# A change to a kernel

A Trainium2 kernel in raw Bass. Each change is traced through the code before it is run; then its result is given, and at the end why.

## The inputs

From the reference program:

~~~python
kernel_name = 'mk_vit_tower_cls_d1_tok_img1024_r4_720e75'
~~~

The reference program's inputs, by name, type and shape:

~~~text
x: float32 [32, 3, 96, 96]
cls_tok: float32 [1, 1, 256]
L0_tok_W: float32 [256, 768]
L0_tok_b: float32 [256]
L0_tok_pos_embd: float32 [1, 36, 256]
L0_attn_Wq: float32 [256, 256]
L0_attn_Wk: float32 [256, 256]
L0_attn_Wv: float32 [256, 256]
L0_attn_Wo: float32 [256, 256]
L0_attn_Wg1: float32 [256, 16]
L0_attn_Wg2: float32 [16, 256]
L0_attn_ln_w: float32 [256]
L0_attn_ln_b: float32 [256]
L0_ffn_gate_weight: float32 [32, 256]
L0_ffn_gate_bias: float32 [32]
L0_ffn_w_gate: float32 [32, 256, 128]
L0_ffn_w_up: float32 [32, 256, 128]
L0_ffn_w_down: float32 [32, 128, 256]
L0_ffn_shared_w_gate: float32 [256, 128]
L0_ffn_shared_w_up: float32 [256, 128]
L0_ffn_shared_w_down: float32 [128, 256]
L0_ffn_anchor_w_gate: float32 [16, 256, 64]
L0_ffn_anchor_w_up: float32 [16, 256, 64]
L0_ffn_anchor_w_down: float32 [16, 64, 256]
~~~

## The kernel

This version passes the check below. Parts that the changes do not touch are left out, as marked.

~~~python
from contextlib import ExitStack
import numpy as np
import concourse.bass as bass
from concourse import mybir
F32 = mybir.dt.float32
I32 = mybir.dt.int32
U32 = mybir.dt.uint32
ALU = mybir.AluOpType
ACT = mybir.ActivationFunctionType
AX = mybir.AxisListType
P = 128
D = 256
KC = D // P
IMAGES, PATCHES = 32, 36
SEQ = PATCHES + 1
TOKENS = IMAGES * SEQ
PC = 3 * 16 * 16 // P
HEADS, HD = 16, 16
TT = 3 * SEQ
TP = 112
TILES = [TT] * (IMAGES // 3) + [IMAGES % 3 * SEQ]
NT = len(TILES)
BLOCKS = [[0, 1, 2, 3], [4, 5, 6, 7], [8, 9, 10]]
BT = 4 * TT
EPS = 1e-5
EXPERTS, GROUPS, TOPK = 32, 4, 6
GE = EXPERTS // GROUPS
ANCHORS = 16
LISTS = EXPERTS + ANCHORS
CHOICES = TOPK + 1
ROUTED_SCALE, ANCHOR_ALPHA = 0.2, 0.1
HIDDEN, ANCHOR_HIDDEN = P, P // 2
UP_COLS, ANCHOR_UP_COLS = KC * 2 * HIDDEN, KC * 2 * ANCHOR_HIDDEN
WX, ANCHOR_WX = UP_COLS + D, ANCHOR_UP_COLS + D
W_COLS = EXPERTS * WX + ANCHORS * ANCHOR_WX
LIST_ROWS = TOKENS
DUMMY_ROW = LISTS * LIST_ROWS
ROW = D + LISTS + 1
ROUTED_TILES = (TOKENS * TOPK + EXPERTS * (P - 1)) // P
ANCHOR_TILES = (TOKENS + ANCHORS * (P - 1)) // P
XT = ROUTED_TILES + ANCHOR_TILES
CH = 4
FILL_ROW = NT * TP
SUM_ROWS = 11 * P
EARLY_COLS = 23276
PIECES = [(0, 4), (4, 8), (8, 10), (10, NT)]
assert FILL_ROW + P <= SUM_ROWS
TABLE_AFTER = 8
BIG = 3.0e38
assert CH == 4 and XT % CH == 0
def cols(t):
    return (t % 4) * TT
def build(nc, pt, wt, posr, brow, wqkv, wo, wg1, wg2, lnwb, gwt, gbias, sgu, sd, wx,
          ident_c, cmask_c, hmask_c, cs_c, before_c, small_c, out):
    with ExitStack() as ctx:
        def sb(name, shape, dt=F32):
            return ctx.enter_context(nc.sbuf_tensor(name, shape, dt))
        def sem(name):
            return ctx.enter_context(nc.semaphore(name))
        W = sb("W", [P, W_COLS])
        taken = [W_COLS - EARLY_COLS]
        late = [taken[0]]
        def early(shape):
            n = int(np.prod(shape))
            v = W[:, taken[0]:taken[0] + n]
            taken[0] += n
            assert taken[0] <= W_COLS
            if len(shape) == 2:
                return v.rearrange("p (a b) -> p a b", b=shape[1])
            if len(shape) == 3:
                return v.rearrange("p (a b c) -> p a b c", b=shape[1], c=shape[2])
            return v
        patches = early([2, PC, BT])
        w_patch = early([PC, D])
        posb = early([D])[0:TT]
        brow_sb = early([D])[0:TT]
# ... lines 77 to 104 left out
        before = sb("before", [P, P])
        ones = sb("ones", [P, P])
        small = sb("small", [P, 3 * LISTS + 16 + 2])
        iota_l, base0, tri4, pcol = (small[:, 0:LISTS], small[:, LISTS:2 * LISTS],
                                     small[:, 2 * LISTS:2 * LISTS + 16], small[:, 2 * LISTS + 16:2 * LISTS + 17])
        w_start = small[:, 2 * LISTS + 17:3 * LISTS + 17]
        h = sb("h", [P, NT, D])
        xrow = sb("xrow", [P, NT, ROW])
        xrow_i = xrow[:, :, :].bitcast(I32)
        x2T = sb("x2T", [P, KC, TOKENS])
        g1T = sb("g1T", [HD, 2, TT])
        e_sb = sb("e_sb", [P, 2 * HEADS * TT])
        energy = e_sb[:, :].rearrange("p (u h t) -> p u h t", u=2, h=HEADS)
        stats = sb("stats", [P, 4, 6])
        mv = sb("mv", [P, 2, 4, 2])
        nwt = sb("nwt", [P, 4, 4])
        nwt_i = nwt[:, :, :].bitcast(I32)
        sig = sb("sig", [P, 4, EXPERTS])
        sc = sb("sc", [P, 4, EXPERTS])
        top8 = sb("top8", [P, 4 * GROUPS, 8])
        gs = sb("gs", [P, 3, 4 * GROUPS])
        cmp = sb("cmp", [P, 2, 4, GROUPS, GROUPS])
        tv = sb("tv", [P, 4, 8])
        ti = sb("ti", [P, 4, 8], U32)
        ai = sb("ai", [P, 4], U32)
        idx = sb("idx", [P, 4, CHOICES])
        chosen = sb("chosen", [P, 4, LISTS])
        base = sb("base", [P, LISTS])
        rnk = sb("rnk", [P, LISTS])
        slot_f = sb("slot_f", [P, CHOICES])
        slot = sb("slot", [P, NT, CHOICES], I32)
        wsum = sb("wsum", [P, 2, 4])
        cnt_i = sb("cnt_i", [P, LISTS], I32)
        tabf = sb("tabf", [P, 6, LISTS])
        tcol = sb("tcol", [P, 8])
        table = sb("table", [1, 3, P], I32)
        fresh, dups = (v[:, :, :].rearrange("p k e -> p (k e)") for v in (sig, sc))
        padrow = sb("padrow", [P, ROW])
        padrow_i = padrow[:, :].bitcast(I32)
        at = [0]
        def later(n):
            v = e_sb[:, at[0]:at[0] + n]
            at[0] += n
            assert at[0] <= 2 * HEADS * TT
            return v
        G = later(4 * ROW).rearrange("p (u r) -> p u r", u=4)
        GT = later(2 * D).rearrange("p (u k s) -> p u k s", u=2, k=KC)
        S = later(2 * P).rearrange("p (u s) -> p u s", u=2)
        H = later(2 * P).rearrange("p (u s) -> p u s", u=2)
        HT = later(2 * P).rearrange("p (u s) -> p u s", u=2)
        UPW = sb("UPW", [P, 2, UP_COLS])
        Y = later(4 * D).rearrange("p (u s) -> p u s", u=4)
        G_i = G.bitcast(I32)
        wcol = sb("wcol", [P, XT])
        tok_of = sb("tok_of", [P, XT], I32)
        tok = sb("tok", [P, CH], I32)
        sums = W[0:TP, 0:CH * NT * D].rearrange("p (c t d) -> p c t d", c=CH, t=NT)
        B = [ctx.enter_context(nc.psum_tensor(f"B{i}", [P, 512], F32)) for i in range(8)]
        rows_d = nc.dram_tensor("rows_d", [DUMMY_ROW + P, ROW], F32).ap()
        sums_d = [nc.dram_tensor(f"sums{c}_d", [SUM_ROWS, D], F32).ap() for c in range(CH)]
        ld = {n: sem(f"ld_{n}") for n in ("patch1", "patch2", "first", "consts", "rest", "lists", "late0", "late1", "late2")}
        chunk = [sem(f"chunk{c}") for c in range(PC)]
        h_emb, xn_ok, xnT_ok = sem("h_emb"), sem("xn_ok"), sem("xnT_ok")
        emb_ps, xnT_ps, qk_ps, v_ps = sem("emb_ps"), sem("xnT_ps"), sem("qk_ps"), sem("v_ps")
        qk_ok, v_ok, g1_ps, g1_ok = sem("qk_ok"), sem("v_ok"), sem("g1_ps"), sem("g1_ok")
        gate_ps, gate_ok, rope_ok = sem("gate_ps"), sem("gate_ok"), sem("rope_ok")
        qkT_ps, qh_ok, kT_ok, qkT_ok = sem("qkT_ps"), sem("qh_ok"), sem("kT_ok"), sem("qkT_ok")
        en_ps, en_ok, av_ps, og_ok = sem("en_ps"), sem("en_ok"), sem("av_ps"), sem("og_ok")
        yn_ok, ynT_ps, ynT_ok, wo_ps, h2_ok = sem("yn_ok"), sem("ynT_ps"), sem("ynT_ok"), sem("wo_ps"), sem("h2_ok")
        x2_ok, x2T_ps, x2T_ok = sem("x2_ok"), sem("x2T_ps"), sem("x2T_ok")
        rt_ps, rt_ok, ch_ok, ch_done, rank_ps, slot_ok = (sem("rt_ps"), sem("rt_ok"), sem("ch_ok"), sem("ch_done"), sem("rank_ps"), sem("slot_ok"))
        dchain, ln_ok = sem("dchain"), sem("ln_ok")
        ini, ini_d = sem("ini"), sem("ini_d")
        scat, scat_anchor, empty = sem("scat"), sem("scat_anchor"), sem("empty")
        cols_ok, table_ps, table_ok = sem("cols_ok"), sem("table_ps"), sem("table_ok")
        sgu_ps, ssilu_ok, sh_ok, shT_ps, shT_ok, sd_ps, hs_ok = (
            sem("sgu_ps"), sem("ssilu_ok"), sem("sh_ok"), sem("shT_ps"), sem("shT_ok"), sem("sd_ps"), sem("hs_ok"))
        g_ld = [sem(f"g_ld{u}") for u in range(4)]
        T_ps, gt_ok, U_ps, silu_ok, H_ok, upw_ok, D_ps, Y_ok = (
            sem("T_ps"), sem("gt_ok"), sem("U_ps"), sem("silu_ok"), sem("H_ok"), sem("upw_ok"), sem("D_ps"), sem("Y_ok"))
        added = [sem(f"added{c}") for c in range(CH)]
        meta_ok = sem("meta_ok")
        fin_ld = [(sem(f"fin_ld{q}a"), sem(f"fin_ld{q}b")) for q in range(len(PIECES))]
        fin_ok, fin_pair, out_st = sem("fin_ok"), sem("fin_pair"), sem("out_st")
        block = ctx.enter_context(nc.Block())
        def group_wait(eng, s, n):
            if n > 0:
                eng.wait_ge(s, n)
        def is_anchor(i, anchor):
            return i >= ROUTED_TILES if isinstance(i, int) else anchor
        def groups(eng, body):
            def straight(lo, hi):
                for i in range(lo, hi):
                    body(i, i, i >= ROUTED_TILES)
            def loop(lo, hi, anchor):
                with eng.Fori(lo // 4, hi // 4) as j:
                    for u in range(4):
                        body(4 * j + u, u + 4, anchor)
            last_routed = (ROUTED_TILES - 2) // 4 * 4
            first_anchor = -(-(ROUTED_TILES + 2) // 4) * 4
            straight(0, 4)
            loop(4, last_routed, False)
            straight(last_routed, first_anchor)
            loop(first_anchor, XT - 4, True)
            straight(XT - 4, XT)
        def entry(engine, q, i, top):
            return nc.values_load(table[0:1, q, bass.ds(i, 1)], engines=(engine,), min_val=0, max_val=top,
                                  skip_runtime_bounds_check_because="the table is computed within these bounds")
        def load_chunk(eng, c):
            eng.dma_start(w_patch[:, c, :], wt[:, c, :]).then_inc(chunk[c], 16)
            eng.dma_start(patches[:, 0, c, :], pt[:, c, 0:BT]).then_inc(chunk[c], 16)
        EMBED_BANK = [0, 1, 2, 3]
        EMBED_BANK_LATER = [7, 6, 7, 6]
        def up_bank(t):
            return B[(6 if t < 4 else 4) + t % 2]
        @block.sync
        def _(sp):
            def load_patches(b):
                n = sum(TILES[t] for t in BLOCKS[b])
                sp.dma_start(patches[:, b % 2, :, 0:n], pt[:, :, b * BT:b * BT + n]).then_inc(ld[f"patch{b}"], 16)
            for c in range(0, PC, 2):
                load_chunk(sp, c)
            for dst, src in ((posb, posr), (brow_sb, brow)):
                sp.dma_start(dst[:, :], src).then_inc(ld["first"], 16)
            for dst, src in ((ident, ident_c), (small, small_c)):
                sp.dma_start(dst[:, :], src).then_inc(ld["consts"], 16)
            sp.dma_start(w_qkv[:, :, :], wqkv).then_inc(ld["consts"], 16)
            sp.dma_start(cossin[:, :, :], cs_c).then_inc(ld["consts"], 16)
            for dst, src in ((causal, cmask_c), (hmask, hmask_c), (before, before_c), (w_g2, wg2), (bias_rt, gbias),
                             (w_sd, sd)):
                sp.dma_start(dst[:, :], src).then_inc(ld["rest"], 16)
            for dst, src in ((w_o, wo), (w_g1, wg1), (ln_wb, lnwb), (w_route, gwt), (w_sgu, sgu)):
                sp.dma_start(dst[:, :, :], src).then_inc(ld["rest"], 16)
            load_patches(1)
            sp.wait_ge(ini, 4)
            sp.dma_start(rows_d[0:DUMMY_ROW, :].rearrange("(l r) n -> r l n", r=LIST_ROWS)[0:P, :, :],
                         padrow[:, :].unsqueeze(1).to_broadcast([P, LISTS, ROW])).then_inc(empty, 16)
            sp.dma_start(W[:, 0:late[0]], wx[:, 0:late[0]]).then_inc(ld["lists"], 16)
            for c in range(CH):
                sp.dma_start(sums_d[c].rearrange("(a p) n -> p a n", p=P),
                             padrow[:, 0:D].unsqueeze(1).to_broadcast([P, SUM_ROWS // P, D])).then_inc(ini_d, 16)
            sp.dma_start(rows_d[DUMMY_ROW:DUMMY_ROW + P, :], padrow[:, :]).then_inc(ini_d, 16)
            sp.wait_ge(emb_ps, len(BLOCKS[0]))
            load_patches(2)
            def load_late(part):
                lo, hi = late[part], late[part + 1]
                sp.dma_start(W[:, lo:hi], wx[:, lo:hi]).then_inc(ld[f"late{part}"], 16)
            sp.wait_ge(h_emb, NT)
            load_late(0)
            sp.wait_ge(og_ok, NT)
            load_late(1)
            sp.wait_ge(slot_ok, NT)
            load_late(2)
# ... lines 258 to 260 left out
            def load_rows(i, u, anchor):
                if isinstance(i, int) and i == ROUTED_TILES:
                    sp.wait_ge(scat_anchor, 16 * NT)
                if not isinstance(i, int) or i >= 4:
                    sp.wait_ge(T_ps, i - 3)
                    sp.wait_ge(meta_ok, i - 3)
                else:
                    sp.wait_ge(en_ok, 4 * NT)
                row = entry(mybir.EngineType.SP, 1, i, DUMMY_ROW)
                sp.dma_start(G[:, u % 4, :], rows_d[bass.ds(row, P), :]).then_inc(g_ld[u % 4], 16)
# ... lines 271 to 284 left out
        def _(pool):
# ... lines 286 to 291 left out
            pool.wait_ge(ini, 4)
            pool.wait_ge(ld["rest"], 16 * 11)
            def split_heads(t):
                n = TILES[t]
                pool.wait_ge(qkT_ok, t + 1)
                if t >= 2:
                    pool.wait_ge(en_ps, 4 * (t - 1))
                for k in range(KC):
                    pool.tensor_tensor(q_heads[:, t % 2, 8 * k:8 * k + 8, 0:n],
                                       qT[:, t % 2, k, 0:n].unsqueeze(1).to_broadcast([P, 8, n]),
                                       hmask[:, :].unsqueeze(2).to_broadcast([P, 8, n]), ALU.mult).then_inc(qh_ok, 1)
            def scatter(t, choices, done):
                n = TILES[t]
                for j in choices:
                    pool.indirect_dma_start(rows_d, bass.IndirectOffsetOnAxis(ap=slot[0:n, t, j:j + 1], axis=0),
                                            xrow[0:n, t, :], None).then_inc(done, 16)
            for b, tiles in enumerate(BLOCKS):
                for t in tiles:
                    split_heads(t)
                if b == 1:
                    pool.wait_ge(empty, 16)
                if b:
                    for t in BLOCKS[b - 1]:
                        pool.wait_ge(slot_ok, t + 1)
                        scatter(t, range(TOPK), scat)
                        scatter(t, [TOPK], scat_anchor)
            for t in BLOCKS[-1]:
                pool.wait_ge(slot_ok, t + 1)
                scatter(t, range(TOPK), scat)
            for t in BLOCKS[-1]:
                scatter(t, [TOPK], scat_anchor)
            def add_rows(i, u, anchor):
                c = u % CH
                pool.wait_ge(Y_ok, i + 1)
                pool.nop(nofuse=True)
                pool.indirect_dma_start(sums_d[c], bass.IndirectOffsetOnAxis(ap=tok[:, c:c + 1], axis=0),
                                        Y[:, c, :], None, compute_op=ALU.add).then_inc(added[c], 16)
            groups(pool, add_rows)
            for q, (lo, hi) in enumerate(PIECES):
                pool.wait_ge(fin_ld[q][1], 16 * 2)
                pool.tensor_tensor(sums[:, 2, lo:hi, :], sums[:, 2, lo:hi, :], sums[:, 3, lo:hi, :],
                                   ALU.add).then_inc(fin_pair, 1)
        @block.tensor
        def _(pe):
            def out_project(t):
                n = TILES[t]
                pe.wait_ge(ynT_ok, t + 1)
                if t >= 2:
                    pe.wait_ge(h2_ok, t - 1)
                for k in range(KC):
                    m = pe.matmul(B[4 + t % 2][0:n, 0:D], ynT[:, t % 2, k, 0:n], w_o[:, k, :],
                                  start=k == 0, stop=k == KC - 1)
                m.then_inc(wo_ps, 1)
            def route(t):
                n, r = TILES[t], t * TT
                pe.wait_ge(x2T_ok, t + 1)
                if t >= 2:
                    pe.wait_ge(rt_ok, t - 1)
                for k in range(KC):
                    m = pe.matmul(B[t % 2][0:n, 0:EXPERTS], x2T[:, k, r:r + n], w_route[:, k, :],
                                  start=k == 0, stop=k == KC - 1)
                m.then_inc(rt_ps, 1)
            def rank(t):
                n, at = TILES[t], t % 4 * P
                pe.wait_ge(ch_ok, t + 1)
                pe.matmul(B[7][0:n, at:at + LISTS], before[0:n, 0:n], chosen[0:n, t % 4, :], start=True, stop=True)
                pe.matmul(B[7][:, at + LISTS:at + 2 * LISTS], ones[0:n, :], chosen[0:n, t % 4, :],
                          start=True, stop=True).then_inc(rank_ps, 1)
            def embed(t, bank):
                n, b = TILES[t], t // 4
                pe.wait_ge(ld[f"patch{b}"], 16)
                for c in range(PC):
                    m = pe.matmul(B[bank][0:n, 0:D], patches[:, b % 2, c, cols(t):cols(t) + n], w_patch[:, c, :],
                                  start=c == 0, stop=c == PC - 1)
                m.then_inc(emb_ps, 1)
            def transpose2(bank, src, n, done):
                for k in range(KC):
                    m = pe.transpose(bank[:, k * TT:k * TT + n], src[0:n, k * P:(k + 1) * P], ident[0:n, 0:n])
                m.then_inc(done, 1)
            def project(t):
                n = TILES[t]
                for ps, lo, hi, done in ((B[4 + t % 2], 0, 2 * D, qk_ps), (B[6 + t % 2], 2 * D, 3 * D, v_ps)):
                    for k in range(KC):
                        m = pe.matmul(ps[0:n, 0:hi - lo], xnT[:, k, cols(t):cols(t) + n], w_qkv[:, k, lo:hi],
                                      start=k == 0, stop=k == KC - 1)
                    m.then_inc(done, 1)
                if t >= 2:
                    pe.wait_ge(gate_ok, t - 1)
                for k in range(KC):
                    m = pe.matmul(B[t % 2][0:HD, D:D + n], w_g1[:, k, :], xnT[:, k, cols(t):cols(t) + n],
                                  start=k == 0, stop=k == KC - 1)
                m.then_inc(g1_ps, 1)
            def gate(t):
                n = TILES[t]
                pe.wait_ge(g1_ok, t + 1)
                if t >= 2:
                    pe.wait_ge(gate_ok, t - 1)
                pe.matmul(B[t % 2][0:n, 0:D], g1T[:, t % 2, 0:n], w_g2[:, :], start=True, stop=True).then_inc(gate_ps, 1)
            def qk_transpose(t):
                n = TILES[t]
                pe.wait_ge(rope_ok, t + 1)
                if t >= 2:
                    pe.wait_ge(qkT_ok, t - 1)
                for k in range(2 * KC):
                    m = pe.transpose(B[2 + t % 2][:, k * TT:k * TT + n], qk[0:n, t % 4, k * P:(k + 1) * P],
                                     ident[0:n, 0:n])
                m.then_inc(qkT_ps, 1)
            def energies(t):
                n = TILES[t]
                for g in range(4):
                    i = 4 * t + g
                    if g % 2 == 0:
                        pe.wait_ge(qh_ok, 2 * t + g // 2 + 1)
                    if i >= 3:
                        pe.wait_ge(en_ok, i - 2)
                    pe.matmul(B[4 + i % 3][0:n, 0:4 * n], kT[:, t % 2, g // 2, 0:n],
                              q_heads[:, t % 2, 4 * g:4 * g + 4, 0:n],
                              start=True, stop=True).then_inc(en_ps, 1)
            def attend(t):
                n = TILES[t]
                pe.wait_ge(en_ok, 4 * t + 4)
                if t >= 2:
                    pe.wait_ge(og_ok, t - 1)
                for hd in range(HEADS):
                    m = pe.matmul(B[t % 2][0:n, hd * HD:(hd + 1) * HD], energy[0:n, t % 2, hd, 0:n],
                                  v_sb[0:n, t % 4, hd * HD:(hd + 1) * HD], start=True, stop=True)
                m.then_inc(av_ps, 1)
            def s_up(t):
                n, r = TILES[t], t * TT
                if t >= 2:
                    pe.wait_ge(sh_ok, t - 1)
                for k in range(KC):
                    m = pe.matmul(up_bank(t)[0:n, 0:D], x2T[:, k, r:r + n], w_sgu[:, k, :],
                                  start=k == 0, stop=k == KC - 1)
                m.then_inc(sgu_ps, 1)
            def s_transpose(t):
                n = TILES[t]
                pe.wait_ge(sh_ok, t + 1)
                if t >= 2:
                    pe.wait_ge(shT_ok, t - 1)
                pe.transpose(B[2 + t % 2][:, 0:n], H[0:n, t % 2, :], ident[0:n, 0:n]).then_inc(shT_ps, 1)
            def s_down(t):
                n = TILES[t]
                pe.wait_ge(shT_ok, t + 1)
                if t >= 2:
                    pe.wait_ge(hs_ok, t - 1)
                pe.matmul(B[t % 2][0:n, 0:D], HT[:, t % 2, 0:n], w_sd[:, :],
                          start=True, stop=True).then_inc(sd_ps, 1)
            for tiles, c in [(BLOCKS[0][:3], c) for c in range(PC)] + [(BLOCKS[0][3:], c) for c in range(PC)]:
                pe.wait_ge(chunk[c], 32)
                for t in tiles:
                    m = pe.matmul(B[EMBED_BANK[t]][0:TILES[t], 0:D], patches[:, 0, c, cols(t):cols(t) + TILES[t]],
                                  w_patch[:, c, :], start=c == 0, stop=c == PC - 1)
                    if c == PC - 1:
                        m.then_inc(emb_ps, 1)
            pe.wait_ge(ld["consts"], 16 * 4)
            pe.wait_ge(ini, 4)
            for b, tiles in enumerate(BLOCKS):
                t0, t1 = tiles[0], tiles[-1] + 1
                for t in tiles:
                    pe.wait_ge(xn_ok, t + 1)
                    if t >= 2:
                        pe.wait_ge(xnT_ok, t - 1)
                    transpose2(B[2 + t % 2], xn[:, t % 4, :], TILES[t], xnT_ps)
                if b == 0:
                    pe.wait_ge(ld["rest"], 16 * 11)
                else:
                    pe.wait_ge(rt_ok, t0)
                for t in tiles:
                    pe.wait_ge(xnT_ok, t + 1)
                    if t >= 2:
                        pe.wait_ge(qk_ok, t - 1)
                        pe.wait_ge(v_ok, t - 1)
                        pe.wait_ge(g1_ok, t - 1)
                    project(t)
                    if t > t0:
                        gate(t - 1)
                    if t == t0 + 2:
                        qk_transpose(t0)
                gate(t1 - 1)
                qk_transpose(t0 + 1)
                if b:
                    pe.wait_ge(v_ok, t1)
                    for t in BLOCKS[b - 1]:
                        rank(t)
                pe.wait_ge(qk_ok, t1)
                pe.wait_ge(v_ok, t1)
                for t in tiles:
                    if t > t0 and t + 1 < t1:
                        qk_transpose(t + 1)
                    energies(t)
                    if t == t0:
                        pe.wait_ge(gate_ok, t1)
                    if t > t0:
                        attend(t - 1)
                following = BLOCKS[b + 1] if b + 1 < len(BLOCKS) else []
                if following:
                    if b:
                        pe.wait_ge(slot_ok, t0)
                    embed(t1, EMBED_BANK_LATER[0])
                attend(t1 - 1)
                if following:
                    embed(t1 + 1, EMBED_BANK_LATER[1])
                else:
                    pe.wait_ge(slot_ok, t0)
                    s_up(0)
                    s_up(1)
                for t in tiles:
                    pe.wait_ge(yn_ok, t + 1)
                    if t >= 2:
                        pe.wait_ge(ynT_ok, t - 1)
                    transpose2(B[2 + t % 2], xn[:, t % 4, :], TILES[t], ynT_ps)
                    if t > t0:
                        out_project(t - 1)
                out_project(t1 - 1)
                for t in following[2:]:
                    pe.wait_ge(h_emb, t - 1)
                    embed(t, EMBED_BANK_LATER[t % 4])
                if not following:
                    pe.wait_ge(ynT_ok, t1)
                    pe.wait_ge(og_ok, t1)
                    s_transpose(0)
                    s_transpose(1)
                    s_down(0)
                    s_down(1)
                    s_up(2)
                    s_up(3)
                    pe.wait_ge(shT_ok, 2)
                    pe.wait_ge(hs_ok, 2)
                for t in tiles:
                    pe.wait_ge(x2_ok, t + 1)
                    if t >= 2:
                        pe.wait_ge(x2T_ok, t - 1)
                    transpose2(B[2 + t % 2], xrow[:, t, :], TILES[t], x2T_ps)
                    if t > t0:
                        route(t - 1)
                route(t1 - 1)
            def table_rows():
                pe.wait_ge(cols_ok, 1)
                for q in range(3):
                    pe.matmul(B[6][0:1, q * P:(q + 1) * P], tcol[:, q:q + 1], ident[:, :], start=True, stop=True)
                pe.matmul(B[6][:, 3 * P:4 * P], ones[:, :], dups[:, :], start=True, stop=True).then_inc(table_ps, 1)
            pe.wait_ge(h2_ok, NT)
            pe.wait_ge(rt_ok, NT)
            s_transpose(2)
            s_transpose(3)
            s_up(4)
            s_up(5)
            s_down(2)
            s_down(3)
            for t in BLOCKS[-1]:
                rank(t)
            for t in range(6, NT):
                s_transpose(t - 2)
                s_up(t)
                s_down(t - 2)
                if t == TABLE_AFTER:
                    table_rows()
            s_transpose(NT - 2)
            s_transpose(NT - 1)
            s_down(NT - 2)
            s_down(NT - 1)
            pe.wait_ge(ld["lists"], 16)
            for part in range(3):
                pe.wait_ge(ld[f"late{part}"], 16)
            pe.wait_ge(table_ok, 1)
            pe.wait_ge(hs_ok, NT)
            pe.wait_ge(shT_ok, NT)
            def turn_rows(i, u):
                pe.wait_ge(g_ld[u % 4], (i - u % 4) * 4 + 16)
                for k in range(KC):
                    m = pe.transpose(B[u % 2][:, k * P:(k + 1) * P], G[:, u % 4, k * P:(k + 1) * P], ident[:, :])
                m.then_inc(T_ps, 1)
            def up(i, u, anchor):
                pe.wait_ge(gt_ok, i + 1)
                pe.wait_ge(upw_ok, i + 1)
                parts = 1 if anchor else 2
                for m in range(parts):
                    for k in range(KC):
                        at = (k * parts + m) * P
                        mm = pe.matmul(B[2 + u % 2][:, m * P:(m + 1) * P], UPW[:, u % 2, at:at + P], GT[:, u % 2, k, :],
                                       start=k == 0, stop=k == KC - 1)
                mm.then_inc(U_ps, 1)
            def down(i, u, anchor):
                size, at = (ANCHOR_WX, ANCHOR_UP_COLS) if anchor else (WX, UP_COLS)
                e = entry(mybir.EngineType.PE, 0, i, W_COLS - size)
                pe.wait_ge(H_ok, i + 1)
                pe.matmul(B[6 + u % 2][:, 0:D], H[:, u % 2, :], W[:, bass.ds(e, size)][:, at:at + D],
                          start=True, stop=True).then_inc(D_ps, 1)
            def list_tile(i, u, anchor):
                up(i, u, anchor)
                if not isinstance(i, int) or i + 2 < XT:
                    turn_rows(i + 2, u + 2)
                if not isinstance(i, int) or i >= 1:
                    down(i - 1, u - 1, is_anchor(i - 1, anchor))
# ... lines 587 to 591 left out
        def _(act):
            for c in range(1, PC, 2):
                load_chunk(act, c)
            def gate_tanh(t):
                n = TILES[t]
                act.wait_ge(gate_ps, t + 1)
                act.activation(gate_th[0:n, t % 4, :], B[t % 2][0:n, 0:D], ACT.Tanh, scale=0.5).then_inc(gate_ok, 1)
            def copy2(dst, bank, n, s, v, done):
                act.wait_ge(s, v)
                act.copy(dst, bank[:, 0:KC * TT].rearrange("p (k t) -> p k t", k=KC)[:, :, 0:n]).then_inc(done, 1)
            def normal(dst, src, t, done):
                n = TILES[t]
                act.activation(dst, src, ACT.Identity, scale=nwt[0:n, 1, t % 4:t % 4 + 1],
                               bias=nwt[0:n, 3, t % 4:t % 4 + 1]).then_inc(done, 1)
            def s_silu(t):
                n = TILES[t]
                act.wait_ge(sgu_ps, t + 1)
                if t >= 2:
                    act.wait_ge(sh_ok, t - 1)
                act.activation(S[0:n, t % 2, :], up_bank(t)[0:n, 0:P], ACT.Silu).then_inc(ssilu_ok, 1)
            def s_copy(t):
                n = TILES[t]
                act.wait_ge(shT_ps, t + 1)
                if t >= 2:
                    act.wait_ge(sd_ps, t - 1)
                act.copy(HT[:, t % 2, 0:n], B[2 + t % 2][:, 0:n]).then_inc(shT_ok, 1)
            def qk_copy(t):
                n = TILES[t]
                act.wait_ge(qkT_ps, t + 1)
                if t >= 2:
                    act.wait_ge(en_ps, 4 * (t - 1))
                act.copy(qT[:, t % 2, :, 0:n], B[2 + t % 2][:, 0:KC * TT]
                         .rearrange("p (k t) -> p k t", k=KC)[:, :, 0:n])
                act.copy(kT[:, t % 2, :, 0:n], B[2 + t % 2][:, KC * TT:2 * KC * TT]
                         .rearrange("p (k t) -> p k t", k=KC)[:, :, 0:n]).then_inc(qkT_ok, 1)
            for b, tiles in enumerate(BLOCKS):
                t0, t1 = tiles[0], tiles[-1] + 1
                def x_copy(t):
                    copy2(xnT[:, :, cols(t):cols(t) + TILES[t]], B[2 + t % 2], TILES[t], xnT_ps, t + 1, xnT_ok)
                act.wait_ge(ln_ok, 3 * b + 1)
                if b:
                    act.wait_ge(ynT_ps, t0)
                for t in tiles:
                    normal(xn[0:TILES[t], t % 4, :], h[0:TILES[t], t, :], t, xn_ok)
                    if t > t0:
                        x_copy(t - 1)
                x_copy(t1 - 1)
                for t in tiles:
                    n = TILES[t]
                    act.wait_ge(qk_ps, t + 1)
                    act.activation(qk[0:n, t % 4, :], B[4 + t % 2][0:n, :], ACT.Silu).then_inc(qk_ok, 1)
                    act.wait_ge(v_ps, t + 1)
                    act.copy(v_sb[0:n, t % 4, :], B[6 + t % 2][0:n, 0:D]).then_inc(v_ok, 1)
                    act.wait_ge(g1_ps, t + 1)
                    if t >= 2:
                        act.wait_ge(gate_ps, t - 1)
                    act.copy(g1T[:, t % 2, 0:n], B[t % 2][0:HD, D:D + n]).then_inc(g1_ok, 1)
                    if t > t0:
                        gate_tanh(t - 1)
                    if t == t0 + 2:
                        qk_copy(t0)
                gate_tanh(t1 - 1)
                for t in tiles[1:]:
                    qk_copy(t)
                def yn_copy(t):
                    n = TILES[t]
                    act.wait_ge(ynT_ps, t + 1)
                    if t >= 2:
                        act.wait_ge(wo_ps, t - 1)
                    for k in range(KC):
                        m = act.activation(ynT[:, t % 2, k, 0:n], B[2 + t % 2][:, k * TT:k * TT + n], ACT.Identity,
                                           scale=ln_wb[:, k, 0:1], bias=ln_wb[:, k, 1:2])
                    m.then_inc(ynT_ok, 1)
                if t1 == NT:
                    s_silu(0)
                    s_silu(1)
                act.wait_ge(ln_ok, 3 * b + 2)
                for t in tiles:
                    normal(xn[0:TILES[t], t % 4, :], xn[0:TILES[t], t % 4, :], t, yn_ok)
                    if t > t0:
                        yn_copy(t - 1)
                yn_copy(t1 - 1)
                def x2_copy(t):
                    n, r = TILES[t], t * TT
                    copy2(x2T[:, :, r:r + n], B[2 + t % 2], n, x2T_ps, t + 1, x2T_ok)
                if t1 == NT:
                    s_copy(0)
                    s_copy(1)
                    s_silu(2)
                    s_silu(3)
                act.wait_ge(ln_ok, 3 * b + 3)
                for t in tiles:
                    normal(xrow[0:TILES[t], t, 0:D], h[0:TILES[t], t, :], t, x2_ok)
                    if t > t0:
                        x2_copy(t - 1)
                x2_copy(t1 - 1)
                for t in tiles:
                    n = TILES[t]
                    act.wait_ge(rt_ps, t + 1)
                    if b:
                        act.wait_ge(ch_done, b)
                    act.activation(sig[0:n, t % 4, :], B[t % 2][0:n, 0:EXPERTS], ACT.Sigmoid).then_inc(rt_ok, 1)
            for t in (2, 3):
                s_copy(t)
            for t in (4, 5):
                s_silu(t)
            for t in range(6, NT):
                s_copy(t - 2)
                s_silu(t)
            s_copy(NT - 2)
            s_copy(NT - 1)
            def list_weights(i, anchor):
                size = ANCHOR_WX if anchor else WX
                return W[:, bass.ds(entry(mybir.EngineType.Activation, 0, i, W_COLS - size), size)]
            def copy_up(weights, u, anchor):
                n = ANCHOR_UP_COLS if anchor else UP_COLS
                act.copy(UPW[:, u % 2, 0:n], weights[:, 0:n]).then_inc(upw_ok, 1)
            def hidden_silu(i, u, anchor):
                n = ANCHOR_HIDDEN if anchor else HIDDEN
                ahead = not isinstance(i, int) or i + 2 < XT
                if ahead:
                    weights = list_weights(i + 2, is_anchor(i + 2, anchor))
                act.wait_ge(U_ps, i + 1)
                act.activation(S[0:n, u % 2, :], B[2 + u % 2][0:n, 0:P], ACT.Silu).then_inc(silu_ok, 1)
                if ahead:
                    copy_up(weights, u + 2, is_anchor(i + 2, anchor))
                if not isinstance(i, int) or i >= 1:
                    weigh(i - 1, u - 1)
            def weigh(i, u):
                act.wait_ge(D_ps, i + 1)
                act.wait_ge(meta_ok, i + 1)
                if not isinstance(i, int) or i >= CH:
                    act.wait_ge(added[u % 4], (i - u % 4) * (16 // CH))
                act.copy(tok[:, u % 4:u % 4 + 1], tok_of[:, bass.ds(i, 1)])
                act.activation(Y[:, u % 4, :], B[6 + u % 2][:, 0:D], ACT.Copy, scale=wcol[:, bass.ds(i, 1)]).then_inc(Y_ok, 1)
            act.wait_ge(ld["lists"], 16)
            for part in range(3):
                act.wait_ge(ld[f"late{part}"], 16)
            act.wait_ge(table_ok, 1)
            copy_up(list_weights(0, False), 0, False)
# ... lines 732 to 735 left out
        def _(dve):
            count, norms = [0], [0]
            def step(ins):
                count[0] += 1
                ins.then_inc(dchain, 1)
                dve.wait_ge(dchain, count[0])
            def stat(src, t, w=0):
                n = TILES[t]
                step(dve.bn_stats(stats[0:n, t % 4, :], src))
                step(dve.bn_aggr(mv[0:n, w, t % 4, :], stats[0:n, t % 4, :]))
            def deviations(k, eps, w=0):
                v, y, a = nwt[:, 0, 0:k], nwt[:, 1, 0:k], nwt[:, 2, 0:k]
                vi, yi = nwt_i[:, 0, 0:k], nwt_i[:, 1, 0:k]
                step(dve.tensor_scalar(v, mv[:, w, 0:k, 1], eps, None, ALU.add))
                step(dve.tensor_scalar(yi, vi, -0.5, float(0x5F3759DF), ALU.mult, ALU.add))
                for _ in range(3):
                    step(dve.scalar_tensor_tensor(a, y, -0.5, y, ALU.mult, ALU.mult))
                    step(dve.tensor_tensor(a, a, v, ALU.mult))
                    step(dve.scalar_tensor_tensor(y, a, 1.5, y, ALU.add, ALU.mult))
                norms[0] += 1
                dve.scalar_tensor_tensor(nwt[:, 3, 0:k], mv[:, w, 0:k, 0], -1.0, y, ALU.mult, ALU.mult).then_inc(ln_ok, 1)
                dve.wait_ge(ln_ok, norms[0])
# ... lines 758 to 808 left out
            def place(t, t1):
                n, at = TILES[t], t % 4 * P
                dve.wait_ge(rank_ps, t1)
                step(dve.tensor_tensor(rnk[0:n, :], B[7][0:n, at:at + LISTS], base[0:n, :], ALU.add))
                dve.tensor_tensor(base[:, :], base[:, :], B[7][:, at + LISTS:at + 2 * LISTS], ALU.add)
                step(dve.tensor_tensor(prod[0:n], oh[0:n, t % 4], rnk[0:n, :].unsqueeze(1).to_broadcast([n, CHOICES, LISTS]),
                                       ALU.mult))
                step(dve.reduce_sum(slot_f[0:n, :], prod[0:n], axis=AX.X))
                dve.tensor_copy(slot[0:n, t, :], slot_f[0:n, :]).then_inc(slot_ok, 1)
                dve.wait_ge(slot_ok, t + 1)
            def embedded(t, bank):
                n = TILES[t]
                dve.wait_ge(emb_ps, t + 1)
                dve.tensor_tensor(h[0:n, t, :], B[bank][0:n, 0:D], posb[0:n, :], ALU.add).then_inc(h_emb, 1)
                dve.wait_ge(h_emb, t + 1)
            def rope(t):
# ... lines 825 to 830 left out
                def tab(i, lo, hi):
                    return cossin[0:n, i, lo:hi].unsqueeze(1).to_broadcast([n, 2 * HEADS, hi - lo])
# ... lines 833 to 837 left out
            def mask_energy(t):
                n = TILES[t]
                if t >= 2:
                    dve.wait_ge(av_ps, t - 1)
                for g in range(4):
                    i = 4 * t + g
                    dve.wait_ge(en_ps, i + 1)
                    dve.tensor_tensor(energy[0:n, t % 2, 4 * g:4 * g + 4, 0:n],
                                      B[4 + i % 3][0:n, 0:4 * n].rearrange("p (h t) -> p h t", h=4),
                                      causal[0:n, 0:n].unsqueeze(1).to_broadcast([n, 4, n]),
                                      ALU.mult).then_inc(en_ok, 1)
            def apply_gate(t):
                n = TILES[t]
                dve.wait_ge(av_ps, t + 1)
                dve.wait_ge(gate_ok, t + 1)
                dve.scalar_tensor_tensor(xn[0:n, t % 4, :], gate_th[0:n, t % 4, :], 1.0,
                                         B[t % 2][0:n, 0:D], ALU.add, ALU.mult).then_inc(og_ok, 1)
                dve.wait_ge(og_ok, t + 1)
                stat(xn[0:n, t % 4, :], t)
            def s_mult(t):
                n = TILES[t]
                dve.wait_ge(ssilu_ok, t + 1)
                if t >= 2:
                    dve.wait_ge(shT_ps, t - 1)
                dve.tensor_tensor(H[0:n, t % 2, :], S[0:n, t % 2, :], up_bank(t)[0:n, P:2 * P],
                                  ALU.mult).then_inc(sh_ok, 1)
            def s_add(t):
                n = TILES[t]
                dve.wait_ge(sd_ps, t + 1)
                dve.tensor_tensor(h[0:n, t, :], B[t % 2][0:n, 0:D], h[0:n, t, :], ALU.add).then_inc(hs_ok, 1)
            step(dve.memset(mv[:, :, :, :], 1.0))
            dve.wait_ge(ld["first"], 16 * 2)
            dve.wait_ge(ini, 4)
            step(dve.tensor_tensor(posb[:, :], posb[:, :], brow_sb[:, :], ALU.add))
            for t in BLOCKS[0]:
                embedded(t, EMBED_BANK[t % 4])
                stat(h[0:TILES[t], t, :], t)
            deviations(len(BLOCKS[0]), EPS)
            dve.wait_ge(ld["consts"], 16 * 4)
            step(dve.tensor_copy(base[:, :], base0))
            dve.wait_ge(ld["rest"], 16 * 11)
            for b, tiles in enumerate(BLOCKS):
                t0, t1 = tiles[0], tiles[-1] + 1
# ... lines 881 to 895 left out
                deviations(len(tiles), 4 * EPS)
                following = BLOCKS[b + 1] if b + 1 < len(BLOCKS) else []
                for t in following[:2]:
                    embedded(t, EMBED_BANK_LATER[t % 4])
                    stat(h[0:TILES[t], t, :], t, 1)
                if not following:
                    s_mult(0)
                    s_mult(1)
# ... lines 904 to 910 left out
                deviations(len(tiles), EPS)
                for t in following[2:]:
                    embedded(t, EMBED_BANK_LATER[t % 4])
                    stat(h[0:TILES[t], t, :], t, 1)
                if not following:
                    s_add(0)
                    s_add(1)
                    s_mult(2)
                    s_mult(3)
                if following:
                    dve.wait_ge(x2_ok, t1)
                    deviations(len(following), EPS, 1)
            def shared(t):
                s_mult(t)
                s_add(t - 2)
# ... lines 926 to 968 left out
            def take_rows(i, v):
                dyn = not isinstance(i, int)
                dve.wait_ge(T_ps, i + 1)
                if dyn or i >= 2:
                    dve.wait_ge(U_ps, i - 1)
                dve.tensor_copy(GT[:, v % 2, :, :].rearrange("p k s -> p (k s)"), B[v % 2][:, 0:D]).then_inc(gt_ok, 1)
                at = entry(mybir.EngineType.DVE, 2, i, ROW - 1)
                dve.tensor_tensor(wcol[:, bass.ds(i, 1)], G[:, v % 4, bass.ds(at, 1)], fresh[:, bass.ds(i, 1)], ALU.mult)
                dve.tensor_copy(tok_of[:, bass.ds(i, 1)], G_i[:, v % 4, ROW - 1:ROW]).then_inc(meta_ok, 1)
            def hidden(i, u, anchor):
                dve.wait_ge(silu_ok, i + 1)
                if anchor:
                    if isinstance(i, int) and i < ROUTED_TILES + 2:
                        dve.memset(H[ANCHOR_HIDDEN:P, u % 2, :], 0.0)
                    n = ANCHOR_HIDDEN
# ... lines 984 to 993 left out
            def add_sums(q, c):
                lo, hi = PIECES[q]
                return dve.tensor_tensor(h[0:TP, lo:hi, :], h[0:TP, lo:hi, :], sums[:, c, lo:hi, :], ALU.add)
# ... lines 997 to 1002 left out
def host_layout(a):
    f = {k: np.asarray(v) for k, v in a.items()}
    def chunks(m):
        return m.reshape(-1, P, m.shape[-1]).transpose(1, 0, 2)
    x = f["x"].reshape(IMAGES, 3, 6, 16, 6, 16).transpose(1, 3, 5, 0, 2, 4).reshape(PC * P, IMAGES, PATCHES)
    patches = np.zeros((PC * P, IMAGES, SEQ), x.dtype)
    patches[:, :, 1:] = x
    pos = np.concatenate([f["cls_tok"][0], f["L0_tok_pos_embd"][0]], 0)
    bias = np.zeros((SEQ, D), pos.dtype)
    bias[1:] = f["L0_tok_b"]
    wq, wk, wv = f["L0_attn_Wq"], f["L0_attn_Wk"], f["L0_attn_Wv"]
    def lists(gate, up, down):
        n, _, hidden = gate.shape
        both = np.stack([m.reshape(n, KC, P, hidden).transpose(2, 0, 1, 3) for m in (gate, up)], 3)
        w = np.zeros((P, n, 2 * KC * hidden + D), gate.dtype)
        w[:, :, 0:2 * KC * hidden] = both.reshape(P, n, 2 * KC * hidden)
        w[0:hidden, :, 2 * KC * hidden:] = down.transpose(1, 0, 2)
        return w.reshape(P, -1)
    wx = np.concatenate([lists(f["L0_ffn_w_gate"], f["L0_ffn_w_up"], f["L0_ffn_w_down"]),
                         lists(f["L0_ffn_anchor_w_gate"], f["L0_ffn_anchor_w_up"], f["L0_ffn_anchor_w_down"])], 1)
    return dict(
        pt=chunks(patches.reshape(PC * P, TOKENS)), wt=chunks(f["L0_tok_W"].T),
        posr=np.tile(pos, (3, 1)), brow=np.tile(bias, (3, 1)),
        wqkv=chunks(np.concatenate([wq, wk, wv], 1)), wo=chunks(f["L0_attn_Wo"]), wg1=chunks(f["L0_attn_Wg1"]),
        wg2=f["L0_attn_Wg2"], lnwb=chunks(np.stack([f["L0_attn_ln_w"], f["L0_attn_ln_b"]], 1)),
        gwt=chunks(f["L0_ffn_gate_weight"].T), gbias=np.tile(f["L0_ffn_gate_bias"], (P, 1)),
# ... lines 1029 to 1039 left out
    before = np.triu(np.ones((P, P), np.float32), 1)
# ... lines 1041 to 1049 left out
def kernel(**inputs):
# ... lines 1051 to 1054 left out
    for name, a in {**host_layout(inputs), **constants()}.items():
        a = np.ascontiguousarray(a)
        arrays[f"in_{name}"] = a
        args[name] = nc.dram_tensor(f"in_{name}", a.shape, mybir.dt.from_np(a.dtype), kind="ExternalInput").ap()
    out = nc.dram_tensor("out_h", (FILL_ROW, D), F32, kind="ExternalOutput").ap()
# ... lines 1060 to 1064 left out
~~~

## The check

Each version is built for the chip and then run in the instruction-level simulator with its race detector on. The run must end, and the outputs must be finite and agree with the reference within bounds. A version can fail by a data race, a semaphore race, a deadlock, NaN or inf, wrong values, a read of memory that it has not written, or a refusal by the build. The simulator fills memory that was never written with NaN and refuses most reads of bytes that still belong to an earlier tile.

## Change 1, to the kernel above

~~~diff
--- before.py
+++ after.py
@@ -168,7 +168,7 @@
         emb_ps, xnT_ps, qk_ps, v_ps = sem("emb_ps"), sem("xnT_ps"), sem("qk_ps"), sem("v_ps")
         qk_ok, v_ok, g1_ps, g1_ok = sem("qk_ok"), sem("v_ok"), sem("g1_ps"), sem("g1_ok")
         gate_ps, gate_ok, rope_ok = sem("gate_ps"), sem("gate_ok"), sem("rope_ok")
-        qkT_ps, qh_ok, kT_ok, qkT_ok = sem("qkT_ps"), sem("qh_ok"), sem("kT_ok"), sem("qkT_ok")
+        qkT_ps, qh_ok, qkT_ok = sem("qkT_ps"), sem("qh_ok"), sem("qkT_ok")
         en_ps, en_ok, av_ps, og_ok = sem("en_ps"), sem("en_ok"), sem("av_ps"), sem("og_ok")
         yn_ok, ynT_ps, ynT_ok, wo_ps, h2_ok = sem("yn_ok"), sem("ynT_ps"), sem("ynT_ok"), sem("wo_ps"), sem("h2_ok")
         x2_ok, x2T_ps, x2T_ok = sem("x2_ok"), sem("x2T_ps"), sem("x2T_ok")
@@ -187,9 +187,6 @@
         fin_ld = [(sem(f"fin_ld{q}a"), sem(f"fin_ld{q}b")) for q in range(len(PIECES))]
         fin_ok, fin_pair, out_st = sem("fin_ok"), sem("fin_pair"), sem("out_st")
         block = ctx.enter_context(nc.Block())
-        def group_wait(eng, s, n):
-            if n > 0:
-                eng.wait_ge(s, n)
         def is_anchor(i, anchor):
             return i >= ROUTED_TILES if isinstance(i, int) else anchor
         def groups(eng, body):
@@ -357,13 +354,16 @@
                 pe.matmul(B[7][0:n, at:at + LISTS], before[0:n, 0:n], chosen[0:n, t % 4, :], start=True, stop=True)
                 pe.matmul(B[7][:, at + LISTS:at + 2 * LISTS], ones[0:n, :], chosen[0:n, t % 4, :],
                           start=True, stop=True).then_inc(rank_ps, 1)
+            def embed_chunk(t, bank, c):
+                n = TILES[t]
+                m = pe.matmul(B[bank][0:n, 0:D], patches[:, t // 4 % 2, c, cols(t):cols(t) + n], w_patch[:, c, :],
+                              start=c == 0, stop=c == PC - 1)
+                if c == PC - 1:
+                    m.then_inc(emb_ps, 1)
             def embed(t, bank):
-                n, b = TILES[t], t // 4
-                pe.wait_ge(ld[f"patch{b}"], 16)
+                pe.wait_ge(ld[f"patch{t // 4}"], 16)
                 for c in range(PC):
-                    m = pe.matmul(B[bank][0:n, 0:D], patches[:, b % 2, c, cols(t):cols(t) + n], w_patch[:, c, :],
-                                  start=c == 0, stop=c == PC - 1)
-                m.then_inc(emb_ps, 1)
+                    embed_chunk(t, bank, c)
             def transpose2(bank, src, n, done):
                 for k in range(KC):
                     m = pe.transpose(bank[:, k * TT:k * TT + n], src[0:n, k * P:(k + 1) * P], ident[0:n, 0:n])
@@ -407,14 +407,16 @@
                     pe.matmul(B[4 + i % 3][0:n, 0:4 * n], kT[:, t % 2, g // 2, 0:n],
                               q_heads[:, t % 2, 4 * g:4 * g + 4, 0:n],
                               start=True, stop=True).then_inc(en_ps, 1)
-            def attend(t):
-                n = TILES[t]
+            def attend(t, between=()):
+                n, between = TILES[t], list(between)
                 pe.wait_ge(en_ok, 4 * t + 4)
                 if t >= 2:
                     pe.wait_ge(og_ok, t - 1)
                 for hd in range(HEADS):
                     m = pe.matmul(B[t % 2][0:n, hd * HD:(hd + 1) * HD], energy[0:n, t % 2, hd, 0:n],
                                   v_sb[0:n, t % 4, hd * HD:(hd + 1) * HD], start=True, stop=True)
+                    if hd % 2 and between:
+                        between.pop(0)()
                 m.then_inc(av_ps, 1)
             def s_up(t):
                 n, r = TILES[t], t * TT
@@ -440,10 +442,7 @@
             for tiles, c in [(BLOCKS[0][:3], c) for c in range(PC)] + [(BLOCKS[0][3:], c) for c in range(PC)]:
                 pe.wait_ge(chunk[c], 32)
                 for t in tiles:
-                    m = pe.matmul(B[EMBED_BANK[t]][0:TILES[t], 0:D], patches[:, 0, c, cols(t):cols(t) + TILES[t]],
-                                  w_patch[:, c, :], start=c == 0, stop=c == PC - 1)
-                    if c == PC - 1:
-                        m.then_inc(emb_ps, 1)
+                    embed_chunk(t, EMBED_BANK[t], c)
             pe.wait_ge(ld["consts"], 16 * 4)
             pe.wait_ge(ini, 4)
             for b, tiles in enumerate(BLOCKS):
@@ -488,14 +487,12 @@
                 if following:
                     if b:
                         pe.wait_ge(slot_ok, t0)
-                    embed(t1, EMBED_BANK_LATER[0])
-                attend(t1 - 1)
-                if following:
+                    pe.wait_ge(ld[f"patch{b + 1}"], 16)
+                    attend(t1 - 1, [lambda c=c: embed_chunk(t1, EMBED_BANK_LATER[0], c) for c in range(PC)])
                     embed(t1 + 1, EMBED_BANK_LATER[1])
                 else:
                     pe.wait_ge(slot_ok, t0)
-                    s_up(0)
-                    s_up(1)
+                    attend(t1 - 1, [lambda: s_up(0), lambda: s_up(1)])
                 for t in tiles:
                     pe.wait_ge(yn_ok, t + 1)
                     if t >= 2:
@@ -663,6 +660,7 @@
                                            scale=ln_wb[:, k, 0:1], bias=ln_wb[:, k, 1:2])
                     m.then_inc(ynT_ok, 1)
                 if t1 == NT:
+                    act.wait_ge(av_ps, NT)
                     s_silu(0)
                     s_silu(1)
                 act.wait_ge(ln_ok, 3 * b + 2)
~~~

### Trace

1. The hunks in order.
 - Semaphore `kT_ok` goes; `qkT_ps, qh_ok, qkT_ok` stay.
 - Helper `group_wait` goes.
 - `embed_chunk(t, bank, c)` is added: it reads `patches[:, t // 4 % 2, c]` and `w_patch[:, c]`, writes `B[bank][0:n, 0:D]`, and increments `emb_ps` at c == PC-1. `embed` calls it.
 - `attend(t, between)` calls one closure after each odd head. Its bank is `B[t % 2]`, its semaphore `av_ps`.
 - The opening embed loop calls `embed_chunk`.
 - In the block loop, the first embed of the next block (bank 7), or `s_up(0)` and `s_up(1)` (banks 6, 7), moves inside `attend(t1 - 1)`.
 - ACT gains `act.wait_ge(av_ps, NT)` before `s_silu(0)`.

2. Removed names. `sem("kT_ok")` has no printed wait or increment, and `group_wait` has no printed call. Lines 258 to 260, 587 to 591, 732 to 735 and others are left out and are not guessed at. No printed line breaks.

3. `embed_chunk` indices. PC = 3*256/128 = 6. `t // 4 % 2` parses as (t//4)%2: t=0..3 gives 0, t=4 gives 1, t=8 gives 0. The old code used 0 in the opening loop and `b % 2` with b = t//4 in `embed`, so these are equal. In the opening loop, tiles 0,1,2 run c=0..5 and increment `emb_ps` at c=5 to 1,2,3; tile 3 then gives 4. Banks are 0..3 as before.

4. Does `attend` consume every closure? `hd % 2` is true for hd = 1,3,...,15, eight times. Six chunks leave at hd = 1,3,5,7,9,11, so c=5 is issued at hd=11 and increments `emb_ps` there. The two `s_up` closures leave at hd=1 and hd=3. The closures bind their own local `m`, so `m.then_inc(av_ps, 1)` still lands on the hd=15 matmul. The lambdas bind `c=c`, and `t1` is read within the same iteration. `between.pop(0)()` runs on a list copy, and the default `()` becomes an empty list.

5. Do interleaved accumulation groups disturb each other? For b=0, `attend(3)` writes bank 1 and the chunks write bank 7; for b=1, `attend(7)` uses bank 1 and the chunks bank 7; for b=2, `attend(10)` uses bank 0 and `s_up` uses 6 and 7. The Trainium skill's PSUM page states that a starting matmul clears written-bits only in the 2 KiB bank it writes. Bank 7 sees start at c=0 and plain accumulation for c=1..5, with nothing else writing bank 7 between them. The attend starts stay in bank 0 or 1.

6. Who used bank 7 before the chunks? At b=0, `project(1)` and `project(3)` wrote it and ACT read it; `pe.wait_ge(v_ok, t1)` with 4 precedes the energies. At b=1 the ranks of tiles 0..3 wrote bank 7 and DVE's `place` read it; `pe.wait_ge(slot_ok, t0)` with 4 still precedes the attend. The energies use `B[4 + i % 3]`, banks 4 to 6, never 7.

7. Patch data. `pe.wait_ge(ld[f"patch{b + 1}"], 16)` stands before the attend. b=0 uses patch1, t1=4, slot 1; b=1 uses patch2, t1=8, slot 0. SP issues patch2 after `emb_ps` >= 4, reached in the opening loop. Neither load depends on attend(3) or attend(7). `embed(t1 + 1, ...)` repeats a wait already met.

8. Can delaying the embed block DVE? `attend(3)` waits `en_ok` >= 16 and `og_ok` >= 2; formerly embed(4) was issued before those waits. DVE waits `emb_ps` for tile 4 in `embedded`, printed after `deviations(len(tiles), 4 * EPS)`, which uses statistics from `apply_gate` of tile 3 and so from `av_ps` 4. No DVE wait on tile 4's embed precedes the masks that raise `en_ok` in the printed code. `emb_ps` 5 now comes just before `av_ps` 4 on the same queue, so no cycle arises.

9. The last block: banks. `s_up(0)` writes bank 6. Energies with i%3==2 also used it, up to i = 4*10+1 = 41. `attend(10)` waits `en_ok` >= 44, the count after i=43, before any head, so all mask reads are done. `project(10)` used bank 6 too, covered by `v_ok` >= 11. `s_up(1)` writes bank 7: the ranks of tiles 4..7 were read by `place`, covered by `slot_ok` >= 8, and `project(9)` by `v_ok`. Does `s_up` itself wait? Only for t >= 2, so neither closure waits.

10. New order of waits: `slot_ok` >= 8 now stands ahead of `attend(10)`, whereas before, in the else branch, it stood behind. Could DVE put `place(4..7)` after `apply_gate(10)`, which needs `av_ps` 11? The DVE calls lie in left-out lines 881 to 895. Evidence from b=1: there PE already waited `slot_ok` >= 4 before `attend(7)`, so `place(0..3)` must precede `apply_gate(7)` in the same loop over blocks. The rank matmuls of tiles 4..7 are issued before PE's energies in b=2. A three-tile block could differ only through unseen spreading code. This remains a small risk, with no printed cycle.

11. Aliasing. `S` is carved from `e_sb` by `later`: G takes 4*305 = 1220 columns, GT 512, so S covers columns 1732 to 1987. `energy` u=0 spans columns 0 to 1775, and u=1 starts at 1776. So S[.,0] at 1732..1859 overlaps both halves, including the u=0 data that `attend(10)` reads. Formerly `sgu_ps` 1 came after all heads of attend(10), so it ordered the write. Now `sgu_ps` 1 fires after head 1, and heads 2..15 may still read. Does anything hold ACT? `act.wait_ge(av_ps, NT)` does: `av_ps` gets one increment per attend, tiles 0..10, and 11 comes from head 15 of tile 10. The skill's TensorE page says MATMULs finish in program order, so all heads have finished reading.

12. DVE's H write. `s_mult(0)` writes H at columns 1988 and up, inside u=1, and waits `ssilu_ok` >= 1, which follows the ACT write after `av_ps` 11. It also stands after the third block's gate statistics. `s_copy` writing HT comes later still on ACT. All alias writers sit behind attend(10).

13. Does the new ACT wait hang? ACT's earlier work for b=2 is the `normal` and `x_copy` calls, the `qk`, `v`, `g1` and gate copies and the `qk_copy` calls of tiles 8 to 10, all issued before it. PE needs those, Pool's `split_heads` and DVE's ropes, masks, gates and `place` calls to reach attend(10), and no printed wait of these is on ACT's later work. `ln_ok` >= 3*2+2, next on ACT, already needed av_ps 11 through DVE. No cycle.

14. Concurrent bank use. While PE writes banks 6 and 7, ACT is past its `v_sb` copies (`v_ok` 11) and held at `av_ps`. DVE's `apply_gate(9)` reads bank 1, and attend(10) writes bank 0. The gate tanh of tile 10 read bank 0 before `gate_ok` 11, waited after energies(8). For `s_up` reads, x2T tiles 0 and 1 were covered by `x2T_ok` in `route`, and `w_sgu` by `ld["rest"]`.

15. Weighing. The riskiest new access is ACT's Silu write into S over energy columns still read by attend(10), closed by `act.wait_ge(av_ps, NT)`. The next risk is the moved `slot_ok` wait, supported by the b=1 order but partly unseen. No fault follows from the printed lines; the forecast is that the version passes.

Verdict before the run: it passes the check (chance of passing: 93 in 100).

### Result

The version passed the check.

## Why change 1 passed

A near version failed with a data race:

~~~text
RaceCondition: Single-core race (core 0)
READ(e_sb) without proper synchronization with prior op WRITE(e_sb) which is Activation instruction #143, but this READ is only synchronized with Activation instructions through #142.
Prior Instruction I-2678 : ACT Activation wait:S[sgu_ps]>=1 out=[dt.float32@e_sb_set+1732:[[3552, 111], [1, 128]]] in=[dt.float32@B6_set:[[512, 111], [1, 128]], 0, 1, 0] func=ActivationFunctionType.Silu  update:S[ssilu_ok]++1
[cut]
~~~

From that version to this one:

~~~diff
--- before.py
+++ after.py
@@ -661,4 +661,5 @@
                     m.then_inc(ynT_ok, 1)
                 if t1 == NT:
+                    act.wait_ge(av_ps, NT)
                     s_silu(0)
                     s_silu(1)
~~~

The easiest break is the write of `S` by `s_silu(0)`. `S` is carved out of `e_sb` and begins at column 4*305 + 512 = 1732. Tile 10 has 74 tokens and uses half 0 of `energy`. Its head 15 occupies columns 1665 to 1738, so it overlaps `S[.,0]` in columns 1732 to 1738.

Before the change, `s_up(0)` was issued after all of `attend(10)`, so `sgu_ps` also implied that the heads were done. Now `s_up(0)` runs after head 1. The line `act.wait_ge(av_ps, NT)` restores the order: `av_ps` reaches 11 only with the last head of tile 10. Tile 9 uses half 1 and was attended earlier on the same queue.

The near version lacks only that line. Its message names the ACT Silu write, `wait:S[sgu_ps]>=1`, at `e_sb_set+1732`, from B6. The reading instruction is cut off; it is likely the head 15 matmul of `attend(10)`. The rule comes from the message and the code: an increment covers work issued up to its own matmul, not the later heads that still read the overlaid columns.

On a chip. No chip run of this version is shown, and a pass in the simulator leaves that open.

The trace in hindsight. The forecast was right. Step 11 decided it: it found the overlay of `S` on `energy`, the early `sgu_ps` and the added wait. Recounting narrows step 11: of the heads still to run, only head 15 meets `S[.,0]`, in seven columns. Step 10's doubt about the moved `slot_ok` wait, which rested on left-out lines 881 to 895, is settled by the run: no deadlock. Steps 8 and 13 also leaned on unseen DVE order, and the run settles them likewise. Step 2's doubt about left-out uses of the removed names is settled because the version built.

To carry over. When a matmul that signals a semaphore moves ahead of other matmuls on its queue, check what its waiters write and whether that memory overlays operands that the later matmuls still read. Here the overlay appears only after adding up the columns carved from `e_sb`.
